# A change to a kernel

A Trainium2 kernel in raw Bass. Each change is traced through the code before it is run; then its result is given, and at the end why.

## The inputs

From the reference program:

~~~python
kernel_name = 'mk_seq_postln_d1_jaxref_r8_38d937'
~~~

The reference program's inputs, by name, type and shape:

~~~text
L0_attn_u: float32 [4, 1024, 128]
L0_attn_W_in: float32 [256, 128]
L0_attn_log_lambda: float32 [256]
L0_attn_W_out: float32 [128, 256]
L0_attn_D: float32 [128]
L0_ffn_ln1_w: float32 [128]
L0_ffn_ln2_w: float32 [128]
L0_ffn_Wq: float32 [128, 128]
L0_ffn_bq: float32 [128]
L0_ffn_Wk: float32 [128, 32]
L0_ffn_bk: float32 [32]
L0_ffn_Wv: float32 [128, 32]
L0_ffn_bv: float32 [32]
L0_ffn_qn_w: float32 [8]
L0_ffn_kn_w: float32 [8]
L0_ffn_Wg: float32 [8, 8]
L0_ffn_bg: float32 [8]
L0_ffn_Wo: float32 [128, 128]
L0_ffn_bo: float32 [128]
L0_ffn_Wr: float32 [128, 8]
L0_ffn_br: float32 [8]
L0_ffn_W1: float32 [8, 128, 512]
L0_ffn_b1: float32 [8, 512]
L0_ffn_W2: float32 [8, 256, 128]
L0_ffn_b2: float32 [8, 128]
~~~

## The kernel

This version passes the check below. Parts that the changes do not touch are left out, as marked.

~~~python
from contextlib import ExitStack
import numpy as np
import concourse.bass as bass
from concourse import mybir
F32 = mybir.dt.float32
BF16 = mybir.dt.bfloat16
I32 = mybir.dt.int32
ALU = mybir.AluOpType
ACT = mybir.ActivationFunctionType
AX_X = mybir.AxisListType.X
P = 128
B, T, D = 4, 1024, 128
# ... lines 13 to 15 left out
GH = NQ // NKV
QW, KW = NQ * HD, NKV * HD
HID, E = 256, 8
LN_EPS, RMS_EPS = 1e-5, 1e-6
CH = 512
NC = T // CH
TQ = CH // P
NT = T // P
CHUNKS = B * NC
RSQRT_MAGIC = float(0x5F3759DF)
# ... lines 26 to 29 left out
RCOLS = GH * RH + GH
TOKENS = B * T
REGION = TOKENS + P
# ... lines 33 to 39 stand in the diff
ROWS = SPARE_BASE + (TILES + 1) * P
ENTRIES = TILES + 1
def attention_units():
    units, subs = [], []
    for c in range(NC):
        for g in range(NKV):
            last = TQ * (c + 1) - 1
            for i in range(last + 1):
                width = CH - P * max(0, i - TQ * c)
                unit = dict(g=g, c=c, i=i, w=width, diag=i >= TQ * c, first=i == 0, last=i == last, subs=[],
# ... lines 50 to 64 left out
PROBS = 3
# ... lines 66 to 80 left out
        for run in runs:
# ... lines 82 to 85 left out
    for t, run, name in pieces:
# ... lines 87 to 96 left out
def number(pieces):
# ... lines 98 to 103 left out
def fillings(kind, b, run):
    where = {}
    for (r, name), j in FILLS[kind].items():
        if r != run:
            continue
        if kind in ("before", "first"):
            n = j + (N_FIRST if kind == "first" else 0)
            where[name] = n % 2, n // 2
        else:
            j += N_OFF
            if kind == "after":
                j -= N_STEADY - len(FILLS["last"])
            where[name] = j % 2, b * (N_STEADY // 2) + j // 2
# ... lines 117 to 123 stand in the diff
        def sem(name):
            return ctx.enter_context(nc.semaphore(name))
        w_in = sb("w_in", [P, STATE])
        w_out = sb("w_out", [P, SH, D])
# ... lines 128 to 132 left out
        idm = sb("idm", [P, P])
# ... lines 134 to 136 left out
        b_qkv = sb("b_qkv", [P, QW + 2 * KW])
        qn_col = sb("qn_col", [P, 1])
# ... lines 139 to 144 stand in the diff
        w_o = sb("w_o", [P, D])
        bo_b = sb("bo_b", [P, D])
        w_r = sb("w_r", [P, E])
        br_b = sb("br_b", [P, E])
        rank8 = sb("rank8", [P, E])
# ... lines 150 to 156 stand in the diff
        tile_no = sb("tile_no", [1, ENTRIES])
        tile_steps = sb("tile_steps", [P, FULL])
        expert_no = sb("expert_no", [1, E])
        w_2 = sb("w_2", [P, E, 2, D])
        cos_t = sb("cos_t", [P, NT, HD])
        sin_t = sb("sin_t", [P, NT, HD])
        u_sb = sb("u_sb", [P, NC, CH])
        xs = sb("xs", [P, NC, SH, CH])
        stats = sb("stats", [P, TQ, 6])
        mv = sb("mv", [P, TQ, 2])
# ... lines 167 to 185 left out
        resid = sb("resid", [P, B * NT, D])
# ... lines 187 to 191 left out
        probs = sb("probs", [P, PROBS, GH, CH])
        oT = sb("oT", [P, NKV, T])
        early = probs[0:E].rearrange("e n j t -> e (n j t)")
# ... lines 195 to 201 left out
        x2 = sb("x2", [P, TQ, D])
        sq = og
# ... lines 204 to 210 stand in the diff
        onehot = sb("onehot", [P, TQ, E])
        no_tokens = sb("no_tokens", [P, E])
        seen = sb("seen", [P, TQ + 1, E])
# ... lines 214 to 251 stand in the diff
        PX, PU, PH, PY = M, [S2[0][:, i, :] for i in range(2)], [S2[1][:, i, :] for i in range(2)], O
        w_loaded = sem("w_loaded")
# ... lines 254 to 264 left out
        dve_held = sem("dve_held")
# ... lines 266 to 269 left out
        x2_kept = sem("x2_kept")
# ... lines 271 to 273 left out
        stacked = [[sem(f"stacked{c}_{g}") for g in range(NKV)] for c in range(NC)]
# ... lines 275 to 283 left out
        exp_neg = sem("exp_neg")
        bias_split_ready = sem("bias_split_ready")
# ... lines 286 to 297 stand in the diff
        up_ready = sem("up_ready")
        sig_ready = sem("sig_ready")
        hid_ready = sem("hid_ready")
# ... lines 301 to 312 stand in the diff
            eng.wait_ge(misc_read[place[0]], place[1] + 1)
        def free_bank(eng, place):
            eng.wait_ge(misc_read[place[0]], place[1])
        def need(eng, sem, n):
            if not (isinstance(n, int) and n <= 0):
                eng.wait_ge(sem, n)
        def over_tiles(eng, step):
            for j in range(RING):
                step(j, j, 0)
            with eng.Fori(1, TILES // RING) as it:
                for j in range(RING):
                    step(it * RING + j, j, it)
        row = lambda ap, n: ap.rearrange("(a n) -> a n", a=1).to_broadcast([n, ap.shape[0]])
        col = lambda ap: ap.rearrange("(p a) -> p a", a=1)
        every = lambda ap, n, m: ap.rearrange("(a b d) -> a b d", a=1, b=1).to_broadcast([n, m, ap.shape[0]])
        heads_col = lambda ap, n: ap.rearrange("(h d a) -> h d a", h=1, a=1).to_broadcast([n, HD, 1])
        EARLY = [
            (w_in[:], WinT), (log_lam[:], log_lambda.rearrange("(k p) -> p k", p=P)), (d_col[:], col(Dvec)),
            (idm[:], ident), (w_out[:], WoutT.rearrange("(k p) d -> p k d", p=P)), (ln1_col[:], col(ln1_w)),
# ... lines 332 to 337 stand in the diff
            (norm_rows[:, 0, :], row(qn_w, P)), (norm_rows[:, 1, :], row(kn_w, P)),
            (mix[:], gate_mix), (w_o[:], Wo), (bo_b[:], row(bo, P)), (w_r[:], Wr), (br_b[:], row(br, P)),
            (rank8[:], row(first_of, P)), (w_1[:], W1.rearrange("e p f -> p e f")),
            (w_2[:], W2.rearrange("e (k p) d -> p e k d", p=P)), (ones_sq[:], all_ones), (before[:], earlier),
            (region_of[:], row(regions, P)), (tile_no[:], row(tile_nos, 1)), (tile_steps[:], row(tile_nos[0:FULL], P)),
            (expert_no[:], row(expert_nos, 1)), (bg_b[:], every(bg, P, NQ)),
# ... lines 344 to 348 left out
        def _(sp):
            def load_u(b, c, later=0):
                sp.dma_start(u_sb[:, c, :], uT[later:][b, :, CH * c:CH * c + CH]).then_inc(u_loaded[c], 16)
            def spill(b, c, later=0):
                span = slice(CH * c, CH * c + CH)
                for g in range(NKV):
                    sp.wait_ge(stacked[c][g], b * STACK + later * STACK)
                sp.wait_ge(parts_ready, b * NC + (later * NC + c + 1))
                for p in range(PARTS):
                    sp.dma_start(q_spill[c, p].rearrange("d h t -> h d t"), q_parts[:, p, span]).then_inc(spilled[c], 16)
                for p in range(PARTS):
                    sp.dma_start(k_spill[c, :, p], k_parts[:, p, span]).then_inc(spilled[c], 16)
            def stack(b, c, g, later=0):
                span = slice(CH * c, CH * c + CH)
                if later:
                    sp.wait_ge(scores_ready, b * NS + (UNITS[LAST[NC - 1, g]]["subs"][-1] + 1))
                sp.wait_ge(spilled[c], b * SPILL + (later * SPILL + SPILL))
                for p in range(PARTS):
                    src = q_spill[c, p:p + 1, :, GH * g:GH * g + GH, :].rearrange("a d h t -> a d (h t)")
                    sp.dma_start(qT[HD * PARTS * p:HD * PARTS * (p + 1), c, GH * g:GH * g + GH, :],
                                 src.to_broadcast([PARTS, HD, GH * CH])).then_inc(stacked[c][g], 16)
                src = k_spill[c, g:g + 1].rearrange("a p d t -> a (p d) t")
                sp.dma_start(kT[0:HD * TERMS, g, span], src.to_broadcast([PARTS, PARTS * HD, CH])).then_inc(stacked[c][g], 16)
            def body(b, prefetch):
                if prefetch:
                    sp.wait_ge(x1_kept, b * NC + 3)
                    sp.sem_inc(sp_held, 1)
# ... lines 376 to 378 left out
                if prefetch:
                    sp.wait_ge(x1_kept, b * NC + 4)
                    sp.sem_inc(sp_held, 1)
# ... lines 382 to 390 left out
            for dst, src in EARLY:
                sp.dma_start(dst, src, allow_slow_non_contiguous=True).then_inc(w_loaded, 16)
            for c in range(NC):
                sp.wait_ge(x1_kept, c + 1)
                load_u(1, c)
            sp.wait_ge(zeroed, 1)
# ... lines 397 to 400 left out
            with sp.Fori(0, B - 2) as b:
                body(b, True)
            body(B - 2, False)
            sp.wait_ge(table_ready, 1)
            for e in range(E):
# ... lines 406 to 426 stand in the diff
            def link(ins):
                ins.then_inc(pool_step, 1)
                state["n"] += 1
                pool.wait_ge(pool_step, state["n"] if state["b"] is None else state["b"] * state["per"] + state["n"])
            def hold():
                pool.sem_inc(pool_held, 1)
            def piece(kind, at, run, name):
                L = fillings(kind, at, run)
                b, c = at + RUNS[run][0], RUNS[run][1]
                cc = b * NC + c
                span = slice(CH * c, CH * c + CH)
                if name == "qkv23":
# ... lines 439 to 441 left out
                    hold()
                    nc.gpsimd.tensor_copy(v_next[:, TQ * c:TQ * c + TQ, :], qkv[:, :, QW + KW:]).then_inc(v_kept, 1)
                elif name == "h2T":
# ... lines 445 to 460 stand in the diff
                    pool.wait_ge(probs_used, (b - 1) * NU + LAST[NC - 1, g] + 1 + PROBS)
                hold()
                nc.gpsimd.tensor_copy(v_pad[:, :, g, 0:HD], v_next[:, :, HD * g:HD * g + HD]).then_inc(v_copied, 1)
            def mask(b, u):
# ... lines 465 to 467 left out
                pr = probs[:, u % PROBS, :, 0:P]
                hold()
                nc.gpsimd.affine_select(out=pr, in_=pr, pattern=[[0, GH], [1, P]], compare_op=ALU.is_ge,
                                        fill=0.0, base=0, channel_multiplier=-1).then_inc(probs_masked, 1)
            def body(kind, b):
                for u in range(NU):
                    if u + 1 < NU:
                        mask(b, u + 1)
                    elif kind != "last":
                        mask(b + 1, 0)
                    if u == 2 and kind != "first":
                        copy_v(b, NKV - 1)
                    if u == LAST[NC - 1, NKV - 2] + 2 and kind != "last":
                        for g in range(NKV - 1):
                            copy_v(b + 1, g)
                    for run, name in PLANS[kind][u]:
# ... lines 484 to 490 stand in the diff
                piece("before", -1, run, name)
            for g in range(NKV):
                copy_v(0, g)
            mask(0, 0)
            body("first", 0)
            with pool.Fori(1, B - 1) as b:
                body("steady", b)
# ... lines 498 to 518 stand in the diff
                act.dma_start(dst, src, allow_slow_non_contiguous=True).then_inc(late_loaded, 16)
            act.wait_ge(w_loaded, 16 * len(EARLY))
            act.sem_inc(scores_read, 2)
            nc.scalar.activation(lam[:], log_lam[:], ACT.Exp, scale=-1.0).then_inc(exp_neg, 1)
            act.wait_ge(w_scaled, 1)
            def piece(kind, at, run, name):
                L = fillings(kind, at, run)
                b, c = at + RUNS[run][0], RUNS[run][1]
                cc = b * NC + c
# ... lines 528 to 535 left out
                elif name == "qT":
                    act.wait_ge(parts_ready, cc)
# ... lines 538 to 543 left out
                elif name == "gate":
                    act.wait_ge(gate_ready, cc + 1)
# ... lines 546 to 553 left out
            def exps(b, u):
                w = UNITS[u]["w"]
                act.wait_ge(probs_used, b * NU + u + 1)
                for n in UNITS[u]["subs"]:
# ... lines 558 to 567 left out
                    nc.scalar.activation(dst, src, ACT.Exp, bias=shift[:], scale=float(HD) ** -0.5).then_inc(scores_read, 1)
# ... lines 569 to 594 left out
            body("first", 0)
            with act.Fori(1, B - 1) as b:
                body("steady", b)
            body("last", B - 1)
            keep_outputs(B - 1, NU - 1)
            for run, name in EPI:
                piece("after", B, run, name)
            def tile_step(k, j, it):
                i = j % 2
                act.wait_ge(up_ready, k + 1)
# ... lines 605 to 625 stand in the diff
            state = dict(n=0, b=None, per=0)
            def link(ins):
                ins.then_inc(dve_step, 1)
# ... lines 629 to 643 stand in the diff
            dve.wait_ge(w_loaded, 16 * len(EARLY))
            dve.wait_ge(exp_neg, 1)
            link(v.tensor_scalar(lam[:], lam[:], 1.0, None, ALU.add))
            link(v.reciprocal(lam[:], lam[:]))
            link(v.tensor_scalar(one_minus_lam[:], lam[:], -1.0, 1.0, ALU.mult, ALU.add))
            link(v.tensor_scalar(d_col[:], d_col[:], 1.0, None, ALU.add))
            v.tensor_scalar(skip_diag[:], idm[:], d_col[:], None, ALU.mult)
            v.tensor_scalar(w_qkv[:], w_qkv[:], ln1_col[:], None, ALU.mult).then_inc(w_scaled, 1)
            def late_constants():
                dve.wait_ge(late_loaded, 16 * len(LATE))
                link(v.tensor_copy(bias_split[:, 0, :], bias_in[:]))
                link(v.tensor_tensor(bias_rest[:], bias_in[:], bias_split[:, 0, :], ALU.subtract))
                link(v.tensor_copy(bias_split[:, 1, :], bias_rest[:]))
                v.tensor_tensor(bias_split[:, 2, :], bias_rest[:], bias_split[:, 1, :], ALU.subtract).then_inc(bias_split_ready, 1)
# ... lines 658 to 665 left out
            def stage_a(L, b, c, name):
                cc = b * NC + c
                if name in ("up0", "up1"):
                    k = int(name[-1])
                    if c:
                        dve.wait_ge(scan_done, cc * SH + (k + 1 - SH))
                    read_bank(dve, L[name])
                    v.tensor_tensor_scan(xs[:, c, k, :], lam[:, k:k + 1].to_broadcast([P, CH]), xs[:, c, k, :],
                                         0.0 if c == 0 else xs[:, c - 1, k, CH - 1:CH],
                                         ALU.mult, ALU.add).then_inc(scan_done, 1)
                elif name == "z":
# ... lines 677 to 681 left out
                    dve.sem_inc(dve_held, 1)
# ... lines 683 to 688 left out
                    dve.wait_ge(x1_kept, cc)
# ... lines 690 to 695 left out
                    v.tensor_copy(resid[:, bass.ds(b * NT + TQ * c, TQ), :], x1[:]).then_inc(x1_kept, 1)
                elif name in ("qkv01", "qkv23"):
                    q0, w3, m = int(name[3]), QW + 2 * KW, M[L[name][0]]
                    dve.wait_ge(v_kept, cc)
# ... lines 700 to 706 left out
                elif name == "kT":
                    span = slice(CH * c, CH * c + CH)
# ... lines 709 to 722 left out
            def rope_and_norm(L, b, c):
# ... lines 724 to 740 left out
                v.tensor_tensor(by_head(kn[:]), ra[:, :, NQ:, :],
                                rs[:, :, NQ:, :].to_broadcast([P, TQ, NKV, HD]), ALU.mult).then_inc(qkn_ready, 1)
            def stage_c(L, b, c, name):
                cc = b * NC + c
                g = gate[:].rearrange("p q h d -> p q (h d)")
                if name in ("row0", "row1", "row2", "row3"):
# ... lines 747 to 756 left out
                    if q == TQ - 1:
                        for name in ("row2", "row3"):
                            read_bank(dve, L[name])
                        v.tensor_tensor(g, g, bg_b[:].rearrange("p h d -> p (h d)").unsqueeze(1).to_broadcast([P, TQ, QW]),
                                        ALU.add).then_inc(gate_ready, 1)
                elif name == "gate":
                    dve.wait_ge(gate_tanh, cc + 1)
                    v.scalar_tensor_tensor(og[:], g, 1.0, o_n[:].rearrange("p q h d -> p q (h d)"),
                                           ALU.add, ALU.mult).then_inc(og_ready, 1)
                elif name == "proj":
                    tiles = bass.ds(b * NT + TQ * c, TQ)
                    dve.wait_ge(x1_kept, cc + 1)
                    dve.wait_ge(x2_kept, cc)
                    filled_bank(dve, L[name])
                    v.tensor_tensor(x2[:], M[L[name][0]][:].rearrange("p (q d) -> p q d", d=D), resid[:, tiles, :],
                                    ALU.add).then_inc(misc_read[L[name][0]], 1)
                    read_bank(dve, L[name])
                    link(v.tensor_tensor(x2[:], x2[:], bo_b[:].unsqueeze(1).to_broadcast([P, TQ, D]), ALU.add))
                    link(v.tensor_tensor(sq[:], x2[:], x2[:], ALU.mult))
                    link(v.tensor_reduce(r2_arg[:], sq[:], AX_X, ALU.add))
# ... lines 777 to 784 stand in the diff
                                    br_b[:].unsqueeze(1).to_broadcast([P, TQ, E]), ALU.add).then_inc(misc_read[L[name][0]], 1)
                    read_bank(dve, L[name])
                    top = lg_max[:].unsqueeze(2).to_broadcast([P, TQ, E])
                    link(v.tensor_reduce(lg_max[:], lg[:], AX_X, ALU.max))
                    link(v.tensor_tensor(lg[:], lg[:], top, ALU.is_ge))
                    link(v.tensor_tensor(lg[:], lg[:], rank8[:].unsqueeze(1).to_broadcast([P, TQ, E]), ALU.mult))
                    link(v.tensor_reduce(lg_max[:], lg[:], AX_X, ALU.max))
                    link(v.tensor_tensor(onehot[:], lg[:], top, ALU.is_equal))
                    for q in range(TQ + 1):
                        ins = v.tensor_tensor(seen[:, q, :], seen[:, (q - 1) % (TQ + 1), :],
                                              onehot[:, q - 1, :] if q else no_tokens[:], ALU.add)
# ... lines 796 to 798 left out
                elif name == "rank":
                    filled_bank(dve, L[name])
                    v.tensor_tensor(slot_f[:], M[L[name][0]][:, 0:TQ * E].rearrange("p (q e) -> p q e", e=E),
                                    region_of[:].unsqueeze(1).to_broadcast([P, TQ, E]), ALU.add).then_inc(misc_read[L[name][0]], 1)
                    read_bank(dve, L[name])
# ... lines 804 to 810 stand in the diff
                L = fillings(kind, at, run)
                b, c = at + RUNS[run][0], RUNS[run][1]
# ... lines 813 to 816 left out
            def body(kind, b):
                for u in range(NU):
                    for run, name in PLANS[kind][u]:
                        piece(kind, b, run, name)
# ... lines 821 to 824 left out
            base = state["n"]
            with dve.Fori(1, B - 1) as b:
                state.update(n=base - DVE_STEPS, b=b, per=DVE_STEPS)
                body("steady", b)
                assert state["n"] == base, state["n"] - base
            state.update(n=base + (B - 2) * DVE_STEPS, b=None)
            body("last", B - 1)
            for run, name in EPI:
                piece("after", B, run, name)
            dve.wait_ge(count_ready, 1)
            link(v.tensor_copy(count[:], PY[1][:, 0:E]))
            link(v.tensor_tensor(fill_row[:], count[0:1, :], region_of[0:1, :], ALU.add))
            over3 = [P, E, FULL]
            link(v.tensor_scalar(count[:], count[:], 1.0 / P, None, ALU.mult))
            link(v.tensor_tensor(over[:], count[:].unsqueeze(2).to_broadcast(over3),
                                 tile_steps[:].unsqueeze(1).to_broadcast(over3), ALU.is_gt))
# ... lines 841 to 850 stand in the diff
            link(v.tensor_tensor(mine_x[:], k3, end_tile[0:1, :].unsqueeze(1).to_broadcast(each), ALU.is_ge))
            link(v.tensor_tensor(mine[:], mine[:], mine_x[:], ALU.subtract))
            link(v.tensor_tensor(mine_x[:], mine[:], expert_no[:].unsqueeze(1).to_broadcast(each), ALU.mult))
            link(v.tensor_reduce(exp_f[:], mine_x[:], AX_X, ALU.add))
            v.tensor_copy(tile_expert[:], exp_f[:])
            link(v.tensor_tensor(mine_x[:], mine[:], region_a[0:1, :].unsqueeze(1).to_broadcast(each), ALU.mult))
            link(v.tensor_reduce(row_f[:], mine_x[:], AX_X, ALU.add))
# ... lines 858 to 871 stand in the diff
                v.tensor_copy(hidT[:, i, :], PH[i][:, 0:HID]).then_inc(hidT_ready, 1)
            def gated(k, i):
# ... lines 874 to 919 stand in the diff
            pe.wait_ge(w_scaled, 1)
            pe.sem_inc(probs_used, PROBS)
            turn_tiles = lambda dst, src: [nc.tensor.transpose(dst[:, P * q:P * q + P], src[:, q, :], idm[:]) for q in range(TQ)][-1]
            def stage_a(L, b, c, name):
                cc = b * NC + c
# ... lines 925 to 930 left out
                elif name == "z":
                    pe.wait_ge(scan_done, cc * SH + SH)
# ... lines 933 to 950 left out
                elif name == "qT":
                    pe.wait_ge(qkn_ready, cc + 1)
# ... lines 953 to 957 left out
            def stage_c(L, b, c, name):
                cc = b * NC + c
# ... lines 960 to 968 left out
                elif name == "ogT":
                    pe.wait_ge(og_ready, cc + 1)
# ... lines 971 to 978 left out
                elif name == "h2T":
                    pe.wait_ge(h2_ready, cc + 1)
                    free_bank(pe, L[name])
                    turn_tiles(m, h2).then_inc(full, 1)
# ... lines 983 to 988 left out
                elif name == "rank":
                    pe.wait_ge(route_ready, cc + 1)
# ... lines 991 to 1031 left out
                             start=unit["first"], stop=unit["last"], tile_position=(0, 32 * j))
# ... lines 1033 to 1052 left out
            body("first", 0)
            with pe.Fori(1, B - 1) as b:
                body("steady", b)
            body("last", B - 1)
            weigh(B - 1, NU - 1)
            for run, name in EPI:
                piece("after", B, run, name)
            mm(PY[1][:, 0:E], ones_sq[:], seen[:, TQ, :], start=True, stop=True).then_inc(count_ready, 1)
# ... lines 1061 to 1067 stand in the diff
                need(pe, hid_ready, k - 1)
                mm(PU[j % 2], xT[:, j % 2, :], w_1[:, bass.ds(e, 1), :].squeeze(1), start=True, stop=False)
                mm(PU[j % 2], ones_bf[:], bias[:, bass.ds(e, 1), 0:2 * HID].squeeze(1), start=False, stop=True).then_inc(up_ready, 1)
            def turn_hidden(k, j):
                pe.wait_ge(hid_ready, k + 1)
                need(pe, hidT_ready, k - 1)
                for f in range(2):
                    ins = nc.tensor.transpose(PH[j % 2][:, P * f:P * f + P], hid[:, j % 2, P * f:P * f + P], idm[:])
                ins.then_inc(hid_turned, 1)
# ... lines 1077 to 1083 stand in the diff
                mm(y, ones_bf[:], bias[:, bass.ds(e, 1), 2 * HID:].squeeze(1), start=False, stop=True).then_inc(y_ready, 1)
            def tile_step(k, j, it):
                first = isinstance(k, int)
                up(k, j)
                if not first or k >= 1:
                    turn_hidden(k - 1, (j - 1) % RING)
                if not first or k >= 2:
                    down(k - 2, (j - 2) % RING)
                turn(k + 1, (j + 1) % RING, it + (j + 1) // RING)
            pe.wait_ge(bias_ready, 16 * PARTS)
            pe.wait_ge(table_ready, 1)
            turn(0, 0, 0)
            over_tiles(pe, tile_step)
            turn_hidden(TILES - 1, (TILES - 1) % RING)
# ... lines 1098 to 1107 stand in the diff
    c, s = np.cos(ang).astype(np.float32), np.sin(ang).astype(np.float32)
    tiled = lambda a: np.ascontiguousarray(a.reshape(NT, P, HD).transpose(1, 0, 2))
    return {"ident": np.eye(P, dtype=np.float32), "cos8": tiled(np.concatenate([c, c], 1)),
# ... lines 1111 to 1117 stand in the diff
    a = {k.replace("L0_attn_", "").replace("L0_ffn_", ""): np.asarray(x) for k, x in inputs.items()}
    gate_mix = np.zeros((P, RCOLS), np.float32)
    for j in range(GH):
        gate_mix[32 * j:32 * j + HD, RH * j:RH * j + HD] = np.diag(np.full(HD, 0.5, np.float32))
        gate_mix[32 * j:32 * j + HD, RH * j + HD:RH * j + RH] = a["Wg"]
        gate_mix[32 * j + HD, GH * RH + j] = 1.0
    arrays = {"uT": a["u"].transpose(0, 2, 1), "WinT": a["W_in"].T, "WoutT": a["W_out"].T, "Dvec": a["D"],
# ... lines 1125 to 1128 left out
    nc = bacc.Bacc("TRN2", target_bir_lowering=False, num_devices=1)
    feed, args = {}, []
    for name in _ORDER:
# ... lines 1132 to 1139 stand in the diff
~~~

## The check

Each version is built for the chip and then run in the instruction-level simulator with its race detector on. The run must end, and the outputs must be finite and agree with the reference within bounds. A version can fail by a data race, a semaphore race, a deadlock, NaN or inf, wrong values, a read of memory that it has not written, or a refusal by the build. The simulator fills memory that was never written with NaN and refuses most reads of bytes that still belong to an earlier tile.

## Change 1, to the kernel above

~~~diff
--- before.py
+++ after.py
@@ -33,7 +33,9 @@
 SPARE = E * REGION
 FULL = TOKENS // P
 TILES = TOKENS // P + E
-RING = 4
+RING = 8
+GROUP = 4
+ROW = 2 * D + 4
 BIAS = 2 * HID + D
 assert TILES % RING == 0
 SPARE_BASE = SPARE - FULL * P
@@ -117,7 +119,7 @@
     return where
 def block_kernel(nc, uT, WinT, log_lambda, WoutT, Dvec, ln1_w, ln2_w, Wq, bq, Wk, bk, Wv, bv, qn_w, kn_w,
                  gate_mix, bg, Wo, bo, Wr, br, W1, b1, W2, b2, ident, cos8, sin8, first_of,
-                 all_ones, earlier, regions, tile_nos, expert_nos, out):
+                 all_ones, earlier, regions, tile_nos, expert_nos, token_nos, out):
     with ExitStack() as ctx:
         def sb(name, shape, dt=F32):
             return ctx.enter_context(nc.sbuf_tensor(name, shape, dt))
@@ -139,6 +141,7 @@
         kn_col = sb("kn_col", [KW, 1])
         norm_rows = sb("norm_rows", [P, 2, HD])
         bound = sb("bound", [P, HD])
+        token_no = sb("token_no", [P, B * NT + 1], I32)
         shift = sb("shift", [P, 1])
         mix = sb("mix", [P, RCOLS])
         bg_b = sb("bg_b", [P, NQ, HD])
@@ -150,7 +153,7 @@
         w_1 = sb("w_1", [P, E, 2 * HID])
         bias = sb("bias", [PARTS, E, BIAS], BF16)
         ones_bf = sb("ones_bf", [PARTS, P], BF16)
-        zero_rows = sb("zero_rows", [P, D])
+        zero_rows = sb("zero_rows", [P, ROW])
         ones_sq = sb("ones_sq", [P, P])
         before = sb("before", [P, P])
         region_of = sb("region_of", [P, E])
@@ -204,7 +207,8 @@
         r2_arg = sb("r2_arg", [P, TQ])
         r2 = sb("r2", [P, TQ])
         r2_tmp = sb("r2_tmp", [P, TQ])
-        h2 = sb("h2", [P, TQ, D])
+        routed = sb("routed", [P, TQ, ROW])
+        h2, last_resid, number = routed[:, :, 0:D], routed[:, :, D:2 * D], routed[:].bitcast(I32)[:, :, 2 * D:2 * D + 1]
         h2T = sb("h2T", [P, CH])
         lg = sb("lg", [P, TQ, E])
         lg_max = sb("lg_max", [P, TQ])
@@ -214,38 +218,35 @@
         slot_f = sb("slot_f", [P, TQ, E])
         slot_s = sb("slot_s", [P, TQ])
         slot = sb("slot", [P, TQ], I32)
-        slots = sb("slots", [P, B * NT])
-        xs_rows = nc.dram_tensor("xs_rows", (ROWS, D), F32, kind="Internal").ap()
-        ys_rows = nc.dram_tensor("ys_rows", (TILES * P, D), F32, kind="Internal").ap()
+        xs_rows = nc.dram_tensor("xs_rows", (ROWS, ROW), F32, kind="Internal").ap()
         count = sb("count", [P, E])
         n_tiles = sb("n_tiles", [P, E])
         end_tile = sb("end_tile", [P, E])
         start_tile = sb("start_tile", [P, E])
-        packed_off = sb("packed_off", [P, E])
-        packed_step = sb("packed_step", [P, E])
-        region_a = sb("region_a", [P, E])
+        region_a = sb("region_a", [1, E])
         row_f = sb("row_f", [1, ENTRIES])
         exp_f = sb("exp_f", [1, ENTRIES])
         tile_row = sb("tile_row", [1, ENTRIES], I32)
         tile_expert = sb("tile_expert", [1, ENTRIES], I32)
         fill_row = sb("fill_row", [1, E], I32)
         carve = oT[:].rearrange("p g t -> p (g t)")
-        slot_ge = carve[:, 2816:3072].rearrange("p (t e) -> p t e", e=E)
-        over = carve[:, 2816:3072].rearrange("p (e n) -> p e n", e=E)
-        mine = carve[0:1, 3072:3072 + ENTRIES * E].rearrange("p (k e) -> p k e", e=E)
-        mine_x = carve[0:1, 3584:3584 + ENTRIES * E].rearrange("p (k e) -> p k e", e=E)
-        x_in = carve[:, 0:512].rearrange("p (n d) -> p n d", d=D)
-        y_sb = carve[:, 512:1024].rearrange("p (n d) -> p n d", d=D)
-        xT = carve[:, 1024:1280].rearrange("p (n d) -> p n d", d=D)
-        sig = carve[:, 1280:1792].rearrange("p (n d) -> p n d", d=HID)
-        hid = carve[:, 1792:2304].rearrange("p (n d) -> p n d", d=HID)
-        hidT = carve[:, 2304:2816].rearrange("p (n d) -> p n d", d=HID)
-        y_tok = probs[:, 0, 0:2, :]
-        z2 = probs[:, 0, 2:4, :]
-        y_out = probs[:, 1, 0:2, :]
-        moved = sb("moved", [P, B * NT])
-        packed = sb("packed", [P, B * NT], I32)
-        index = sb("index", [P, 2, TQ], I32)
+        over = carve[:, 3072:3328].rearrange("p (e n) -> p e n", e=E)
+        mine = carve[0:1, 3328:3328 + ENTRIES * E].rearrange("p (k e) -> p k e", e=E)
+        mine_x = carve[0:1, 3696:3696 + ENTRIES * E].rearrange("p (k e) -> p k e", e=E)
+        xT = carve[:, 0:256].rearrange("p (n d) -> p n d", d=D)
+        sig = carve[:, 256:768].rearrange("p (n d) -> p n d", d=HID)
+        hid = carve[:, 768:1280].rearrange("p (n d) -> p n d", d=HID)
+        hidT = carve[:, 1280:1792].rearrange("p (n d) -> p n d", d=HID)
+        z_stats = carve[:, 1792:1792 + 6 * RING].rearrange("p (n x) -> p n x", x=6)
+        z_mv = carve[:, 1856:1856 + 2 * RING].rearrange("p (n x) -> p n x", x=2)
+        z_arg, z_rs, z_tmp = [carve[:, 1920 + RING * i:1920 + RING * i + RING] for i in range(3)]
+        x_in = probs[:, 0:2].rearrange("p n j t -> p (n j t)")[:, 0:RING * ROW].rearrange("p (n x) -> p n x", x=ROW)
+        x_number = x_in.bitcast(I32)[:, :, 2 * D:2 * D + 1]
+        late_probs = probs[:, 2].rearrange("p j t -> p (j t)")
+        z = late_probs[:, 0:RING * D].rearrange("p (n d) -> p n d", d=D)
+        z_out = carve[:, 1984:1984 + RING * D].rearrange("p (n d) -> p n d", d=D)
+        number_kept = sb("number_kept", [P, RING], I32)
+        number_out = sb("number_out", [P, RING], I32)
         S2 = [ctx.enter_context(nc.psum_tensor(f"scores{i}", [P, 2, CH], F32)) for i in range(2)]
         O = [ctx.enter_context(nc.psum_tensor(f"outputs{i}", [P, CH], F32)) for i in range(2)]
         M = [ctx.enter_context(nc.psum_tensor(f"misc{i}", [P, CH], F32)) for i in range(2)]
@@ -286,12 +287,11 @@
         bias_ready = sem("bias_ready")
         route_ready = sem("route_ready")
         slot_ready = sem("slot_ready")
-        slots_kept = sem("slots_kept")
+        numbered = sem("numbered")
         scattered = sem("scattered")
         count_ready = sem("count_ready")
         table_ready = sem("table_ready")
         filled = sem("filled")
-        packed_ready = sem("packed_ready")
         x_loaded = [sem(f"x_loaded{i}") for i in range(RING)]
         x_turned = sem("x_turned")
         xT_ready = sem("xT_ready")
@@ -301,12 +301,10 @@
         hid_turned = sem("hid_turned")
         hidT_ready = sem("hidT_ready")
         y_ready = sem("y_ready")
-        y_copied = sem("y_copied")
-        y_kept = [sem(f"y_kept{i}") for i in range(RING)]
-        gathered = [sem(f"gathered{i}") for i in range(2)]
-        y_tok_read = sem("y_tok_read")
-        y_final = sem("y_final")
-        stored = [sem(f"stored{i}") for i in range(2)]
+        z_ready = sem("z_ready")
+        z_counted = sem("z_counted")
+        out_ready = sem("out_ready")
+        out_stored = [sem(f"out_stored{i}") for i in range(RING)]
         def filled_bank(eng, place):
             eng.wait_ge(misc_full[place[0]], place[1] + 1)
         def read_bank(eng, place):
@@ -332,6 +330,7 @@
             (w_qkv[:, 0:QW], Wq), (w_qkv[:, QW:QW + KW], Wk), (w_qkv[:, QW + KW:], Wv),
             (b_qkv[:, 0:QW], row(bq, P)), (b_qkv[:, QW:QW + KW], row(bk, P)), (b_qkv[:, QW + KW:], row(bv, P)),
             (cos_t[:], cos8), (sin_t[:], sin8), (qn_col[:], heads_col(qn_w, NQ)), (kn_col[:], heads_col(kn_w, NKV)),
+            (token_no[:], token_nos),
         ]
         LATE = [
             (bias_in[:, 0:2 * HID], b1), (bias_in[:, 2 * HID:], b2), (ln2_col[:], col(ln2_w)),
@@ -406,21 +405,17 @@
                 r = sp.value_load(fill_row[0:1, e:e + 1], min_val=0, max_val=ROWS - P)
                 sp.dma_start(xs_rows[bass.ds(r, P), :], zero_rows[:]).then_inc(filled, 16)
             spare = xs_rows[SPARE:ROWS, :].rearrange("(n p) d -> p n d", p=P)
-            sp.dma_start(spare, zero_rows[:].unsqueeze(1).to_broadcast([P, ENTRIES - FULL, D])).then_inc(filled, 16)
+            sp.dma_start(spare, zero_rows[:].unsqueeze(1).to_broadcast([P, ENTRIES - FULL, ROW])).then_inc(filled, 16)
             sp.wait_ge(scattered, 16 * B * NT)
             sp.wait_ge(filled, 16 * (E + 1))
             def load(k, j, it):
-                need(sp, x_turned, k - RING + 1)
+                need(sp, z_ready, k - RING + 1)
                 r = sp.value_load(tile_row[0:1, bass.ds(k, 1)], min_val=0, max_val=ROWS - P)
                 sp.dma_start(x_in[:, j, :], xs_rows[bass.ds(r, P), :]).then_inc(x_loaded[j], 16)
             over_tiles(sp, load)
             load(TILES, 0, TILES // RING)
-            with sp.Fori(0, CHUNKS // 2) as m:
-                for j in range(2):
-                    sp.wait_ge(y_final, m * 2 + j + 1)
-                    sp.dma_start(out[bass.ds(m * 2 + j, 1)].rearrange("a p q d -> (a p) (q d)"), y_out[:, j, :]).then_inc(stored[j], 16)
-            for j in range(2):
-                sp.wait_ge(stored[j], 16 * CHUNKS // 2 + 16)
+            for j in range(RING):
+                sp.wait_ge(out_stored[j], 16 * (TILES // RING))
         @block.gpsimd
         def _(pool):
             state = dict(n=0, b=None, per=0)
@@ -445,16 +440,16 @@
                     pool.wait_ge(h2_ready, cc + 1)
                     hold()
                     tiles = resid[:, bass.ds(b * NT + TQ * c, TQ), :]
-                    nc.gpsimd.tensor_tensor(tiles, tiles, x2[:], ALU.add).then_inc(x2_kept, 1)
+                    nc.gpsimd.tensor_tensor(last_resid, tiles, x2[:], ALU.add).then_inc(x2_kept, 1)
                 elif name.startswith("scatter"):
                     q = int(name[-1])
                     if q == 0:
                         pool.wait_ge(slot_ready, cc + 1)
+                        pool.wait_ge(x2_kept, cc + 1)
                         hold()
-                        nc.gpsimd.tensor_copy(slots[:, bass.ds(b * NT + TQ * c, TQ)], slot[:]).then_inc(slots_kept, 1)
                     nc.gpsimd.indirect_dma_start(
                         xs_rows, bass.IndirectOffsetOnAxis(ap=slot[:, q:q + 1], axis=0),
-                        h2[:, q, :], None).then_inc(scattered, 16)
+                        routed[:, q, :], None).then_inc(scattered, 16)
             def copy_v(b, g):
                 pool.wait_ge(v_kept, b * NC + NC)
                 if not (isinstance(b, int) and b == 0):
@@ -484,7 +479,10 @@
                         piece(kind, b, run, name)
             link(nc.gpsimd.memset(qT[:], 0.0))
             link(nc.gpsimd.memset(kT[:], 0.0))
-            nc.gpsimd.memset(zero_rows[:], 0.0)
+            link(nc.gpsimd.memset(zero_rows[:], 0.0))
+            link(nc.gpsimd.memset(routed[:, :, 2 * D + 1:], 0.0))
+            pool.wait_ge(w_loaded, 16 * len(EARLY))
+            nc.gpsimd.tensor_copy(zero_rows[:].bitcast(I32)[:, 2 * D:2 * D + 1], token_no[:, B * NT:])
             link(nc.gpsimd.memset(v_pad[:], 0.0))
             nc.gpsimd.memset(v_pad[:, :, :, HD:HD + 1], 1.0).then_inc(zeroed, 1)
             for run, name in PRO:
@@ -498,21 +496,12 @@
             body("last", B - 1)
             for run, name in EPI:
                 piece("after", B, run, name)
-            for j in range(RING):
-                pool.wait_ge(y_kept[j], 16 * (TILES // RING))
-            pool.wait_ge(packed_ready, 1)
-            base = state["n"]
-            with pool.Fori(0, CHUNKS // 2) as m:
-                state.update(n=base, b=m, per=2)
-                for j in range(2):
-                    pool.wait_ge(y_tok_read, m * 2 + j + 1)
-                    hold()
-                    link(nc.gpsimd.tensor_copy(index[:, j, :], packed[:, bass.ds((m * 2 + j) * TQ, TQ)]))
-                    hold()
-                    for q in range(TQ):
-                        nc.gpsimd.indirect_dma_start(
-                            y_tok[:, j, P * q:P * q + P], None, ys_rows,
-                            bass.IndirectOffsetOnAxis(ap=index[:, j, q:q + 1], axis=0)).then_inc(gathered[j], 16)
+            def store(k, j, it):
+                pool.wait_ge(out_ready, (it + 1) * (RING // GROUP) + j // GROUP + 1)
+                hold()
+                nc.gpsimd.indirect_dma_start(
+                    out, bass.IndirectOffsetOnAxis(ap=number_out[:, j:j + 1], axis=0), z_out[:, j, :], None).then_inc(out_stored[j], 16)
+            over_tiles(pool, store)
         @block.scalar
         def _(act):
             for dst, src in LATE:
@@ -605,21 +594,13 @@
                 need(act, hid_ready, k - 1)
                 nc.scalar.activation(sig[:, i, :], PU[i][:, HID:], ACT.Sigmoid).then_inc(sig_ready, 1)
                 turn_at(k + 1, (j + 1) % 2)
-                keep(k - 2, (j - 2) % RING)
             def turn_at(k, i):
                 need(act, up_ready, k - 1)
                 act.wait_ge(x_turned, k + 1)
                 nc.scalar.activation(xT[:, i, :], PX[i][:, 0:P], ACT.Copy).then_inc(xT_ready, 1)
-            def keep(k, j):
-                if isinstance(k, int) and k < 0:
-                    return
-                act.wait_ge(y_copied, k + 1)
-                act.dma_start(ys_rows[bass.ds(k * P, P), :], y_sb[:, j, :]).then_inc(y_kept[j], 16)
             act.wait_ge(table_ready, 1)
             turn_at(0, 0)
             over_tiles(act, tile_step)
-            for k in (TILES - 2, TILES - 1):
-                keep(k, k % RING)
         @block.vector
         def _(dve):
             v = nc.vector
@@ -629,15 +610,17 @@
                 state["n"] += 1
                 dve.wait_ge(dve_step, state["n"] if state["b"] is None else state["b"] * state["per"] + state["n"])
             def rsqrt(y, x, tmp):
+                first_guess(y, x)
+                for _ in range(3):
+                    newton(y, x, tmp)
+            def first_guess(y, x):
                 link(v.tensor_scalar(y.bitcast(I32), x.bitcast(I32), -0.5, RSQRT_MAGIC, ALU.mult, ALU.add))
-                for _ in range(3):
-                    link(v.scalar_tensor_tensor(tmp, y, -0.5, y, ALU.mult, ALU.mult))
-                    link(v.tensor_tensor(tmp, tmp, x, ALU.mult))
-                    link(v.scalar_tensor_tensor(y, tmp, 1.5, y, ALU.add, ALU.mult))
+            def newton(y, x, tmp):
+                link(v.scalar_tensor_tensor(tmp, y, -0.5, y, ALU.mult, ALU.mult))
+                link(v.tensor_tensor(tmp, tmp, x, ALU.mult))
+                link(v.scalar_tensor_tensor(y, tmp, 1.5, y, ALU.add, ALU.mult))
             dve.sem_inc(o_read, 2)
-            dve.sem_inc(y_tok_read, 2)
-            for j in range(2):
-                dve.sem_inc(stored[j], 16)
+            dve.sem_inc(out_ready, RING // GROUP)
             v.memset(ones_bf[:], 1.0)
             v.memset(seen[:], 0.0)
             v.memset(no_tokens[:], 0.0)
@@ -777,8 +760,9 @@
                     link(v.tensor_scalar(r2_arg[:], r2_arg[:], 1.0 / D, RMS_EPS, ALU.mult, ALU.add))
                     rsqrt(r2[:], r2_arg[:], r2_tmp[:])
                     dve.wait_ge(scattered, cc * (16 * TQ))
-                    v.tensor_tensor(h2[:], x2[:], r2[:].unsqueeze(2).to_broadcast([P, TQ, D]),
+                    v.tensor_tensor(h2, x2[:], r2[:].unsqueeze(2).to_broadcast([P, TQ, D]),
                                     ALU.mult).then_inc(h2_ready, 1)
+                    v.tensor_copy(number, token_no[:, tiles].unsqueeze(2))
                 elif name == "logits":
                     filled_bank(dve, L[name])
                     v.tensor_tensor(lg[:], M[L[name][0]][:, 0:TQ * E].rearrange("p (q e) -> p q e", e=E),
@@ -804,7 +788,6 @@
                     link(v.tensor_tensor(slot_f[:], slot_f[:], onehot[:], ALU.mult))
                     link(v.tensor_reduce(slot_s[:], slot_f[:], AX_X, ALU.add))
                     dve.wait_ge(scattered, cc * (16 * TQ))
-                    dve.wait_ge(slots_kept, cc)
                     dve.sem_inc(dve_held, 1)
                     v.tensor_copy(slot[:], slot_s[:]).then_inc(slot_ready, 1)
             def piece(kind, at, run, name):
@@ -841,10 +824,8 @@
             link(v.tensor_reduce(n_tiles[:], over[:], AX_X, ALU.add))
             link(v.tensor_tensor_scan(end_tile[:], ones_sq[:, 0:E], n_tiles[:], 0.0, ALU.mult, ALU.add))
             link(v.tensor_tensor(start_tile[:], end_tile[:], n_tiles[:], ALU.subtract))
-            link(v.scalar_tensor_tensor(packed_off[:], start_tile[:], float(P), region_of[:], ALU.mult, ALU.subtract))
-            v.tensor_copy(packed_step[:, 0:1], packed_off[:, 0:1])
-            v.tensor_tensor(packed_step[:, 1:], packed_off[:, 1:], packed_off[:, 0:E - 1], ALU.subtract)
-            link(v.tensor_scalar(region_a[:], packed_off[:], -1.0, -float(SPARE_BASE), ALU.mult, ALU.add))
+            link(v.scalar_tensor_tensor(region_a[:], start_tile[0:1, :], -float(P), region_of[0:1, :], ALU.mult, ALU.add))
+            link(v.tensor_scalar(region_a[:], region_a[:], -float(SPARE_BASE), None, ALU.add))
             each = [1, ENTRIES, E]
             k3 = tile_no[:].unsqueeze(2).to_broadcast(each)
             link(v.tensor_tensor(mine[:], k3, start_tile[0:1, :].unsqueeze(1).to_broadcast(each), ALU.is_ge))
@@ -858,14 +839,6 @@
             link(v.scalar_tensor_tensor(row_f[:], tile_no[:], float(P), row_f[:], ALU.mult, ALU.add))
             link(v.tensor_scalar(row_f[:], row_f[:], float(SPARE_BASE), None, ALU.add))
             v.tensor_copy(tile_row[:], row_f[:]).then_inc(table_ready, 1)
-            dve.wait_ge(slots_kept, CHUNKS)
-            dve.wait_ge(x2_kept, CHUNKS)
-            all3 = [P, B * NT, E]
-            link(v.tensor_tensor(slot_ge[:], slots[:].unsqueeze(2).to_broadcast(all3),
-                                 region_of[:].unsqueeze(1).to_broadcast(all3), ALU.is_ge))
-            link(v.tensor_tensor(slot_ge[:], slot_ge[:], packed_step[:].unsqueeze(1).to_broadcast(all3), ALU.mult))
-            link(v.tensor_reduce(moved[:], slot_ge[:], AX_X, ALU.add))
-            v.tensor_tensor(packed[:], slots[:], moved[:], ALU.add).then_inc(packed_ready, 1)
             def turned(k, i):
                 dve.wait_ge(hid_turned, k + 1)
                 need(dve, y_ready, k - 1)
@@ -874,46 +847,66 @@
                 dve.wait_ge(sig_ready, k + 1)
                 need(dve, hid_turned, k - 1)
                 v.tensor_tensor(hid[:, i, :], PU[i][:, 0:HID], sig[:, i, :], ALU.mult).then_inc(hid_ready, 1)
-            def result(k, j):
+            def result(k, j, it):
                 dve.wait_ge(y_ready, k + 1)
-                need(dve, y_kept[j], (k - j) // RING * 16 if isinstance(k, int) else (k - j) * (16 // RING))
-                v.tensor_copy(y_sb[:, j, :], PY[j % 2][:, 0:D]).then_inc(y_copied, 1)
+                dve.wait_ge(out_ready, it * (RING // GROUP) + j // GROUP + 1)
+                dve.sem_inc(dve_held, 1)
+                v.tensor_copy(number_kept[:, j:j + 1], x_number[:, j, :])
+                v.tensor_tensor(z[:, j, :], PY[j % 2][:, 0:D], x_in[:, j, D:2 * D], ALU.add).then_inc(z_ready, 1)
+            def norm(part, g, it):
+                tiles = range(g * GROUP, g * GROUP + GROUP)
+                span = slice(g * GROUP, g * GROUP + GROUP)
+                if part == 0:
+                    for j in tiles:
+                        ins = v.bn_aggr(z_mv[:, j, :], z_stats[:, j, :])
+                    link(ins)
+                    link(v.tensor_scalar(z_arg[:, span], z_mv[:, span, 1], LN_EPS, None, ALU.add))
+                    first_guess(z_rs[:, span], z_arg[:, span])
+                elif part == 1:
+                    newton(z_rs[:, span], z_arg[:, span], z_tmp[:, span])
+                    newton(z_rs[:, span], z_arg[:, span], z_tmp[:, span])
+                elif part == 2:
+                    newton(z_rs[:, span], z_arg[:, span], z_tmp[:, span])
+                else:
+                    for j in tiles:
+                        need(dve, out_stored[j], it * 16 - 16)
+                    dve.sem_inc(dve_held, 1)
+                    v.tensor_copy(number_out[:, span], number_kept[:, span])
+                    for j in tiles:
+                        ins = v.tensor_scalar(z_out[:, j, :], z[:, j, :], z_mv[:, j, 0:1], z_rs[:, j:j + 1],
+                                              ALU.subtract, ALU.mult)
+                    ins.then_inc(out_ready, 1)
+            def measure(k, j):
+                dve.wait_ge(z_ready, k + 1)
+                v.bn_stats(z_stats[:, j, :], z[:, j, :]).then_inc(z_counted, 1)
             def tile_step(k, j, it):
                 first = isinstance(k, int)
-                if not first or k >= 1:
+                if not first or k < TILES:
+                    gated(k, j % 2)
+                if not first or 1 <= k <= TILES:
                     turned(k - 1, (j - 1) % 2)
-                gated(k, j % 2)
-                if not first or k >= 2:
-                    result(k - 2, (j - 2) % RING)
-            over_tiles(dve, tile_step)
-            turned(TILES - 1, (TILES - 1) % 2)
-            result(TILES - 2, (TILES - 2) % RING)
-            result(TILES - 1, (TILES - 1) % RING)
+                part = (j - GROUP + 1) % GROUP
+                if not first or GROUP + 3 <= k < TILES + GROUP + part:
+                    if part == 0:
+                        dve.wait_ge(z_counted, k - GROUP + 1)
+                        dve.sem_inc(dve_held, 1)
+                    norm(part, (j - GROUP - part) % RING // GROUP, it)
+                if not first or 2 <= k <= TILES + 1:
+                    result(k - 2, (j - 2) % RING, it + (j - 2) // RING)
+                if not first or 3 <= k <= TILES + 2:
+                    measure(k - 3, (j - 3) % RING)
             base = state["n"]
-            with dve.Fori(0, CHUNKS // 2) as m:
-                state.update(n=base, b=m, per=DVE_STEPS_F)
-                for j in range(2):
-                    n = m * 2 + j
-                    z = z2[:, j, :].rearrange("p (q d) -> p q d", d=D)
-                    dve.wait_ge(gathered[j], m * (16 * TQ) + 16 * TQ)
-                    v.tensor_tensor(z, y_tok[:, j, :].rearrange("p (q d) -> p q d", d=D),
-                                    resid[:, bass.ds(n * TQ, TQ), :], ALU.add).then_inc(y_tok_read, 1)
-                    dve.wait_ge(y_tok_read, n + 1 + 2)
-                    for q in range(TQ):
-                        ins = v.bn_stats(stats[:, q, :], z[:, q, :])
-                    link(ins)
-                    dve.sem_inc(dve_held, 1)
-                    for q in range(TQ):
-                        ins = v.bn_aggr(mv[:, q, :], stats[:, q, :])
-                    link(ins)
-                    link(v.tensor_scalar(r2_arg[:], mv[:, :, 1], LN_EPS, None, ALU.add))
-                    rsqrt(r2[:], r2_arg[:], r2_tmp[:])
-                    dve.wait_ge(stored[j], m * 16 + 16)
-                    for q in range(TQ):
-                        ins = v.tensor_scalar(y_out[:, j, P * q:P * q + P], z[:, q, :], mv[:, q, 0:1], r2[:, q:q + 1],
-                                              ALU.subtract, ALU.mult)
-                    ins.then_inc(y_final, 1)
-                assert state["n"] - base == DVE_STEPS_F, state["n"] - base
+            for k in range(2 * RING):
+                tile_step(k, k % RING, k // RING)
+            base = state["n"]
+            with dve.Fori(2, TILES // RING) as it:
+                state.update(n=base - 2 * TILE_STEPS, b=it, per=TILE_STEPS)
+                for j in range(RING):
+                    tile_step(it * RING + j, j, it)
+                assert state["n"] == base - TILE_STEPS, state["n"] - base
+            state.update(n=base + (TILES // RING - 2) * TILE_STEPS, b=None)
+            for k in range(TILES, TILES + 2 * GROUP - 1):
+                tile_step(k, k % RING, TILES // RING)
         @block.tensor
         def _(pe):
             mm = nc.tensor.matmul
@@ -1061,7 +1054,7 @@
             def turn(k, j, it):
                 pe.wait_ge(x_loaded[j], it * 16 + 16)
                 need(pe, xT_ready, k - 1)
-                nc.tensor.transpose(PX[j % 2][:, 0:P], x_in[:, j, :], idm[:]).then_inc(x_turned, 1)
+                nc.tensor.transpose(PX[j % 2][:, 0:P], x_in[:, j, 0:D], idm[:]).then_inc(x_turned, 1)
             def up(k, j):
                 e = pe.value_load(tile_expert[0:1, bass.ds(k, 1)], min_val=0, max_val=E - 1)
                 pe.wait_ge(xT_ready, k + 1)
@@ -1077,7 +1070,7 @@
             def down(k, j):
                 e = pe.value_load(tile_expert[0:1, bass.ds(k, 1)], min_val=0, max_val=E - 1)
                 pe.wait_ge(hidT_ready, k + 1)
-                need(pe, y_copied, k - 1)
+                need(pe, z_ready, k - 1)
                 y = PY[j % 2][:, 0:D]
                 for f in range(2):
                     mm(y, hidT[:, j % 2, P * f:P * f + P], w_2[:, bass.ds(e, 1), f, :].squeeze(1), start=f == 0, stop=False)
@@ -1098,10 +1091,10 @@
             down(TILES - 2, (TILES - 2) % RING)
             down(TILES - 1, (TILES - 1) % RING)
 DVE_STEPS = 124
-DVE_STEPS_F = 26
+TILE_STEPS = 24
 _ORDER = ["uT", "WinT", "log_lambda", "WoutT", "Dvec", "ln1_w", "ln2_w", "Wq", "bq", "Wk", "bk", "Wv", "bv", "qn_w",
           "kn_w", "gate_mix", "bg", "Wo", "bo", "Wr", "br", "W1", "b1", "W2", "b2", "ident", "cos8", "sin8", "first_of",
-          "all_ones", "earlier", "regions", "tile_nos", "expert_nos"]
+          "all_ones", "earlier", "regions", "tile_nos", "expert_nos", "token_nos"]
 def shape_constants():
     inv_freq = (np.float32(1.0) / np.float32(10000.0) ** (np.arange(0, HD, 2, dtype=np.float32) / np.float32(HD))).astype(np.float32)
     ang = np.arange(T, dtype=np.float32)[:, None] * inv_freq[None, :]
@@ -1111,7 +1104,8 @@
             "sin8": tiled(np.concatenate([-s, s], 1)), "first_of": np.arange(E, 0, -1).astype(np.float32),
             "all_ones": np.ones((P, P), np.float32), "earlier": np.triu(np.ones((P, P), np.float32), 1),
             "regions": (np.arange(E) * REGION).astype(np.float32), "tile_nos": np.arange(ENTRIES).astype(np.float32),
-            "expert_nos": np.arange(E).astype(np.float32)}
+            "expert_nos": np.arange(E).astype(np.float32),
+            "token_nos": (np.arange(P)[:, None] + P * np.arange(B * NT + 1)[None, :]).astype(np.int32)}
 def kernel(**inputs):
     import concourse.bacc as bacc
     from concourse.bass_utils import run_bass_kernel_spmd
@@ -1132,8 +1126,8 @@
         x = np.ascontiguousarray(arrays[name])
         feed[f"in_{name}"] = x
         args.append(nc.dram_tensor(f"in_{name}", x.shape, mybir.dt.from_np(x.dtype), kind="ExternalInput").ap())
-    out = nc.dram_tensor("out", (CHUNKS, P, TQ, D), F32, kind="ExternalOutput").ap()
+    out = nc.dram_tensor("out", (TOKENS + P, D), F32, kind="ExternalOutput").ap()
     block_kernel(nc, *args, out)
     r = run_bass_kernel_spmd(nc, [feed], core_ids=[0])
     got = np.asarray(r.results[0]["out"])
-    return got.transpose(0, 2, 1, 3).reshape(B, T, D)
+    return got[0:TOKENS].reshape(B, T, D)
~~~

### Trace

1. Hunks in order.
 - RING 4→8, GROUP=4, ROW=260; `token_nos` argument, `token_no` [P,33] I32, `zero_rows` widened to ROW.
 - `routed` [P,4,260] holds `h2`, `last_resid`, `number`; `xs_rows` rows widen; `ys_rows`, `slots`, `packed*`, `moved`, `index` go.
 - `carve` re-cut; `x_in` moves into `probs`; `number_kept`, `number_out` added.
 - Semaphores: `numbered`, `z_ready`, `z_counted`, `out_ready`, `out_stored[8]` in; y_copied, y_kept, y_tok_read, y_final, gathered, stored, slots_kept, packed_ready out.
 - SP: loads gated by `z_ready`; final wait on `out_stored`.
 - Pool: resid sum into `last_resid`, scatter of `routed`, init copies, `store` loop to `out`.
 - ACT: `keep` goes. DVE: `number` copy, region_a arithmetic, result/measure/norm pipeline, TILE_STEPS=24.
 - PE: transpose of 0:D, `z_ready` wait. Host: `out` is (TOKENS+P, D).

2. Carving. TILES = 32+8 = 40, ENTRIES = 41, 40 % 8 = 0. In `carve`: xT 0-256, sig 256-768, hid 768-1280, hidT 1280-1792, z_stats 1792-1840, z_mv 1856-1872, z_arg/z_rs/z_tmp 1920-1944, z_out 1984-3008, over 3072-3328, mine 3328-3656, mine_x 3696-4024. Old mine_x ended at 3912. NKV is left out; 4024 fits NKV=4, and with T=1024 the old bound already needs 4. No pair overlaps. x_in needs 8*260 = 2080 of the two probs slots; the old `probs[:, 0, 2:4, :]` shows at least 4 rows of 512, so 4096 are there. z takes 1024 of 2048.

3. Does the load overwrite live probs? SP loads after `table_ready`, which follows `count_ready`, incremented by PE's matmul after `weigh(B - 1, NU - 1)` and the epilogue. PE matmuls complete in program order by the Trainium skill's tensor-engine page, so probs reads are over. Closed.

4. Routed rows. DVE: `dve.wait_ge(scattered, cc * (16 * TQ))`, then h2 (h2_ready), then `number`, which has no increment. Could the scatter read `number` early? Pool waits `slot_ready` cc+1, from a later DVE instruction behind linked ones; the VectorE queue is strict FIFO. `last_resid` is written by Pool after h2_ready cc+1, hence after the scattered wait, and scatter q=0 has `pool.wait_ge(x2_kept, cc + 1)`. Columns 257-259 are written by the linked memset. With 0:128, 128:256 and 256, every byte of a row is written.

5. `slot` is read directly by the scatters and rewritten only after `dve.wait_ge(scattered, cc * (16 * TQ))`. The removed `slots_kept` protected only the deleted copy. The sum reaches `z` as y + (resid + x2), as before.

6. zero_rows: linked memset, wait on w_loaded, then column 256 from token_no column 32, which is 4096+p. The following linked v_pad memset and `zeroed` come after it on Pool, and each core handles its own partitions. SP issues all EARLY loads before `sp.wait_ge(zeroed, 1)`, so no cycle. Widened fills cover the partial tiles and spare rows, so x_in never loads unwritten bytes.

7. region_a: old -(128*start - region) - SPARE_BASE; new start*(-128) + region, then - SPARE_BASE. Equal. Its shape [1,E] matches the uses at 0:1.

8. DVE steps. part = (j+1)%4. k=7: part 0, (7-4)//4 = group 0, waits z_counted 4; measure(3) ran at step 6. k=8, 9, 10: parts 1, 2, 3, each (…)%8 = 3, group 0. k=11..14: value 7, group 1. Links: part 0 has 3, part 1 has 6, part 2 has 3, part 3 none: 12 per group, 24 per ring. At it=2 the wait base is base-48+48+1 = base+1; the assert base-24 holds; the tail starts at base+72. Correct.

9. out_ready starts at 2. Tile 8 result runs in step 10 and waits 1*2+0+1 = 3; norm part 3 of group 0, earlier in the same step, raises it to 3. Tile 12 in step 14 waits 4, met the same way. At k=16, (j-2)//8 = -1 turns it into 1, slot 6: tile 14 waits 2+1+1 = 4, met. Last: k=41 gives tile 39, it 4, slot 7, wait 10; eight groups done plus 2 gives 10. Closed.

10. Does norm overwrite stored rows? k=18, it=2 waits out_stored[0..3] ≥ 16, the first ring's store. Tail k=42 and k=46 use it=5 and wait 64, four stores per slot. Pool's store of tile 0 waits 2+0+1 = 3; tile 39 waits 10+1+1 = 12, the final value 2+10. SP waits 80 on each slot. No deadlock.

11. Load ring. Load k≥8 waits z_ready ≥ k-7, so result(k-8) has read x_number and columns 128:256, and `y_ready` already followed the transpose. Load 40 waits 33; PE turn(40) waits 5*16+16 = 96, the sixth load of slot 0. PE down(k) waits z_ready ≥ k-1, so PY[k%2] was read by result(k-2).

12. DVE now does gated(k) before turned(k-1). Gated needs sig k, which needs up(k). PE's up(k) precedes turn_hidden(k-1) and needs hid_ready only k-1. PE then reaches turn_hidden(k-1) with hid_ready k met. No cycle. hidT slot reuse waits y_ready.

13. z, z_mv, z_rs, number_kept: tile 8 overwrites z[0] after waiting out_ready 3, signalled by the group's last read. Measure waits z_ready. z_mv of group 0 is rewritten at step 15, after step 10's reads. bn_aggr, arg, guess and newton are linked. `norm` part 3 reads z_rs linked in part 2. PY is the only PSUM tensor input in `result`.

14. Output scatter. Padding rows carry TOKENS+p. All rows of one DMA are distinct. Across DMAs they are not: spare tiles each write rows 4096-4223, and Pool issues j=0..3 of a group with no wait between. The Trainium skill's DMA page says two DMAs on one queue are not ordered in their writes, so the final padding bytes are undetermined. The returned slice is `got[0:TOKENS]`, and every real token is in exactly one row, so results are unaffected. Whether the detector reports overlapping rows of indirect writes from one Pool queue is not settled by the code: the earlier scatters of one chunk to xs_rows are also mutually unordered but name disjoint rows. This suspicion stays open.

15. Build matters. Semaphores: 12 removed, 12 added, plus 4 more x_loaded: net 4; the total is left out. Space grows about 2.3 KiB per partition, total not formable. token_no is I32 into I32 if the left-out array lines keep the dtype. Integers up to 4223 copy exactly through fp32.

16. Weighing: ring, group and step counts agree, and every SBUF reuse has a wait. The riskiest access is the repeated padding row in `out`; it is a possible DRAM write-write race, harmless in value through the slice `got[0:TOKENS]`. The riskiest SBUF access, the x_number read against the next load, closes on `need(sp, z_ready, k - RING + 1)`. A pass is forecast, with a data race on the padding rows as the main alternative.

Verdict before the run: it passes the check (chance of passing: 66 in 100).

### Result

The version failed with a data race.

~~~text
RaceCondition: Single-core race (core 0)
WRITE(out) without proper synchronization with prior op WRITE(out) that updates out_stored0 to 32, but this WRITE only waited on out_stored0 >= 16. Both are SDMA packets (numbered per (queue, engine) ring, over the whole run, in the order their producers registered them): prior is packet #40 on SWDGE queue 0 (qPoolDynamic) engine 12; current is packet #45 on SWDGE queue 0 (qPoolDynamic) engine 4: different SDMA engines of one queue, and nothing but a waited semaphore orders packets across engines. Remedy: wait the earlier DMA's semaphore before issuing the later one, or keep every packet of on [cut]
Prior Instruction I-1438 :  PL DMACopy out=[dt.float32@out_set:[[128, 4224], [1, 128]]] in=[dt.float32@oT_set+1984:[[4096, 128], [1, 128]], dt.int32@number_out_set:[[8, 128], [1, 1]], R[Pool_last_index_1436]] queue=qPoolDynamic mode=Copy oob_is_err=True cce_op=AluOpType.bypass single_packet=False ant_dge_precooked=False  update:S[out_stored0]+=16
Current Instruction I-1465 :  PL DMACopy out=[dt.float32@out_set:[[128, 4224], [1, 128]]] in=[dt.float32@oT_set+2624:[[4096, 128], [1, 128]], dt.int32@number_out_set+5:[[8, 128], [1, 1]], R[Pool_last_index_1463]] queue=qPoolDynamic mode=Copy oob_is_err=True cce_op=AluOpType.bypass single_packet=False ant_dge_precooked=False  update:S[out_stored5]+=16
~~~

## Trying a fix

Step 14 found it: I-1438 is slot 0's second store, tile 8; I-1465 is slot 5's, tile 13, on another engine. Its out_stored0 >= 16 comes through `norm`; 32 is never awaited. Each store must wait for its predecessor's full count. The message is cut.

~~~diff
--- before.py
+++ after.py
@@ -498,4 +498,5 @@
                 piece("after", B, run, name)
             def store(k, j, it):
+                need(pool, out_stored[(j - 1) % RING], it * 16 + (16 if j else 0))
                 pool.wait_ge(out_ready, (it + 1) * (RING // GROUP) + j // GROUP + 1)
                 hold()
~~~

Slot j waits for slot j-1's count it * 16 + 16, and slot 0 for slot 7's it * 16, skipped at tile 0. Pool's order then chains all 40 output writes. The predecessor is already issued, so no cycle arises, and each uncounted increment follows the wait. No space or step count changes. What remains is a fault in the tail or in values that the first race hid. Chance of passing: 86 in 100.

The patched version passed the check.

The run confirms that chaining the stores removes the reported race and that no second fault shows; the patched version was not run on a chip. It over-orders: the padding overlap is cured, but full tiles with disjoint rows also wait, so overlap between output stores is given up. "32 is never awaited" is false: `norm` waits for it at step 26, but the write of tile 13 is issued without that wait.

## Why change 1 failed

The deciding rule is in the message and on the Trainium skill's DMA page alike: one queue does not order DMAs across engines, and a waited completion semaphore does.

At least 32 tiles hold tokens, so tiles 8 and 13 are likely the partly filled last tiles of two experts. The fills at `fill_row` give both padding numbers from 4096 up.

Before the change each tile went to its own rows `k * P` of `ys_rows`, and `out` was written by chunk, so no padding row reached it.

On a chip only the final bytes of rows 4096 to 4223 are undetermined, and `got[0:TOKENS]` drops them. By the code only the checker objects. The chip was not run.

The trace in hindsight. Step 14 reached the fault and then left it open: "Whether the detector reports overlapping rows of indirect writes from one Pool queue is not settled by the code". It had already established repeated rows and no wait, which is what the check names as a data race. Discarding the bytes in `got[0:TOKENS]` answers for the values, not for the race, yet step 16 let it outweigh the race. Its comparison with `xs_rows` should have told the other way, since those rows are disjoint.

Step 14 also named only spare tiles. The fill `xs_rows[bass.ds(r, P), :], zero_rows[:]` puts the same numbers in partly filled tiles, so the overlap can start well before tile 32. The missing wait is not confined to one group either: tiles 8 and 13 lie in different groups.

Step 15 miscounts semaphores. With `y_kept` at four, `gathered` and `stored` at two each, and five single ones, 13 go. Twelve named ones and four more `x_loaded` come, so the net is 3, not 4. The ring, group and step counts of steps 8 to 10 hold, and the patched version leaves them as they are.

To carry over. When padding rows of a scatter get real destination numbers, check that no two DMAs without a completion wait between them name the same DRAM row, even if the host discards that row. Count the partly filled tiles as well as the empty ones.
